# Zeroing of the count row in the first block, and the placement of the tile search and near gather in the node block

A Trainium2 kernel in raw Bass, reviewed for correctness before it was run.

## The reference

~~~python
import numpy as np
import jax
import jax.numpy as jnp
def _softmax(x, axis=-1):
    return jax.nn.softmax(x, axis=axis)
def _gelu(x):
    return jax.nn.gelu(x, approximate=True)
def _silu(x):
    return jax.nn.silu(x)
def _sigmoid(x):
    return jax.nn.sigmoid(x)
def _layernorm(x, axis=-1, eps=1e-05):
    m = jnp.mean(x, axis=axis, keepdims=True)
    v = jnp.var(x, axis=axis, keepdims=True)
    return (x - m) / jnp.sqrt(v + eps)
def _scatter_add(tgt, idx, src, axis=0):
    return tgt.at[idx].add(src)
def _segment_sum(src, seg, n):
    return jax.ops.segment_sum(src, seg, n)
kernel_name = 'mk_gnn_resnorm_d2_gnn_r8_58814a'
def setup_inputs(seed: int=0):
    np.random.seed(seed)
    _w = jnp.asarray
    def _rec_inputs():
        import jax
        import jax.numpy as jnp
        _gk = jax.random.key(seed)
        x = -0.0001006 + 1 * jax.random.normal(jax.random.fold_in(_gk, 1), (6250, 96), jnp.float32)
        src = jax.random.randint(jax.random.fold_in(_gk, 2), (100000,), 0, 6250, jnp.int32)
        dst = jax.random.randint(jax.random.fold_in(_gk, 3), (100000,), 0, 6250, jnp.int32)
        _o = jnp.argsort(dst, stable=True)
        src = src[_o]
        dst = dst[_o]
        edge_attr_96 = 5.93493e-05 + 1.00006 * jax.random.normal(jax.random.fold_in(_gk, 11), (100000, 96), jnp.float32)
        return (x, src, dst, edge_attr_96)
    x, src, dst, edge_attr_96 = _rec_inputs()
    def _L0_gnn_setup():
        import jax, jax.numpy as jnp
        import numpy as np
        N_NODES = 6250
        N_EDGES = 100000
        NIN = 96
        NOUT = 96
        key = jax.random.key(seed)
        ks = jax.random.split(key, 10)
        s = 1.0 / np.sqrt(NIN)
        so = 1.0 / np.sqrt(NOUT)
        return {'x': jax.random.normal(ks[0], (N_NODES, NIN), dtype=jnp.float32), 'edge_index': jax.random.randint(ks[1], (2, N_EDGES), 0, N_NODES, dtype=jnp.int64), 'edge_attr': jax.random.normal(ks[2], (N_EDGES, NIN), dtype=jnp.float32), 'W_edge': jax.random.uniform(ks[3], (NIN, NIN), jnp.float32, -s, s), 'b_edge': jax.random.uniform(ks[4], (NIN,), jnp.float32, -s, s), 'eps': jnp.zeros((), dtype=jnp.float32), 'W1': jax.random.uniform(ks[5], (NOUT, NIN), jnp.float32, -s, s), 'b1': jax.random.uniform(ks[6], (NOUT,), jnp.float32, -s, s), 'W2': jax.random.uniform(ks[7], (NOUT, NOUT), jnp.float32, -so, so), 'b2': jax.random.uniform(ks[8], (NOUT,), jnp.float32, -so, so)}
    _L0_gnn_all = _L0_gnn_setup()
    _L0_gnn_in = {k: v for k, v in _L0_gnn_all.items() if k in ('W_edge', 'b_edge', 'eps', 'W1', 'b1', 'W2', 'b2')}
    del _L0_gnn_all
    def _L1_gnn_setup():
        import jax, jax.numpy as jnp
        import numpy as np
        N = 6250
        E = 100000
        D_IN = 96
        D_OUT = 96
        ALPHA = 0.5
        key = jax.random.key(seed)
        k1, k2, k3, k4, k5, k6 = jax.random.split(key, 6)
        x = jax.random.normal(k1, (N, D_IN), dtype=jnp.float32)
        edge_index = jax.random.randint(k2, (2, E), 0, N, dtype=jnp.int32)
        s = 1.0 / np.sqrt(D_IN)
        W_sd = jax.random.uniform(k3, (D_OUT, D_IN), jnp.float32, -s, s)
        b_sd = jax.random.uniform(k4, (D_OUT,), jnp.float32, -s, s)
        W_ds = jax.random.uniform(k5, (D_OUT, D_IN), jnp.float32, -s, s)
        b_ds = jax.random.uniform(k6, (D_OUT,), jnp.float32, -s, s)
        return {'x': x, 'W_sd': W_sd, 'b_sd': b_sd, 'W_ds': W_ds, 'b_ds': b_ds, 'edge_index': edge_index}
    _L1_gnn_all = _L1_gnn_setup()
    _L1_gnn_in = {k: v for k, v in _L1_gnn_all.items() if k in ('W_sd', 'b_sd', 'W_ds', 'b_ds')}
    del _L1_gnn_all
    return {'x': x, 'src': src, 'dst': dst, 'edge_attr_96': edge_attr_96, 'L0_gnn_W_edge': _L0_gnn_in['W_edge'], 'L0_gnn_b_edge': _L0_gnn_in['b_edge'], 'L0_gnn_eps': _L0_gnn_in['eps'], 'L0_gnn_W1': _L0_gnn_in['W1'], 'L0_gnn_b1': _L0_gnn_in['b1'], 'L0_gnn_W2': _L0_gnn_in['W2'], 'L0_gnn_b2': _L0_gnn_in['b2'], 'L1_gnn_W_sd': _L1_gnn_in['W_sd'], 'L1_gnn_b_sd': _L1_gnn_in['b_sd'], 'L1_gnn_W_ds': _L1_gnn_in['W_ds'], 'L1_gnn_b_ds': _L1_gnn_in['b_ds']}
def reference(x, src, dst, edge_attr_96, L0_gnn_W_edge, L0_gnn_b_edge, L0_gnn_eps, L0_gnn_W1, L0_gnn_b1, L0_gnn_W2, L0_gnn_b2, L1_gnn_W_sd, L1_gnn_b_sd, L1_gnn_W_ds, L1_gnn_b_ds):
    import jax
    import jax.numpy as jnp
    def _L0_gnn_ref(x, edge_index, edge_attr, W_edge, b_edge, eps, W1, b1, W2, b2):
        import jax, jax.numpy as jnp
        import numpy as np
        N_NODES = 6250
        N_EDGES = 100000
        NIN = 96
        NOUT = 96
        ea = edge_attr @ W_edge.T + b_edge
        src, dst = (edge_index[0], edge_index[1])
        msg = jax.nn.relu(x[src] + ea)
        aggr = jax.ops.segment_sum(msg, dst, num_segments=N_NODES)
        h = (1.0 + eps) * x + aggr
        h = jax.nn.relu(h @ W1.T + b1)
        return h @ W2.T + b2
    def _L1_gnn_ref(x, W_sd, b_sd, W_ds, b_ds, edge_index):
        import jax, jax.numpy as jnp
        import numpy as np
        N = 6250
        E = 100000
        D_IN = 96
        D_OUT = 96
        ALPHA = 0.5
        row, col = (edge_index[0], edge_index[1])
        ones = jnp.ones(row.shape, x.dtype)
        out_deg = jax.ops.segment_sum(ones, row, num_segments=N)
        in_deg = jax.ops.segment_sum(ones, col, num_segments=N)
        out_is = jnp.where(out_deg > 0, jax.lax.rsqrt(out_deg), 0.0)
        in_is = jnp.where(in_deg > 0, jax.lax.rsqrt(in_deg), 0.0)
        val = out_is[row] * in_is[col]
        agg = jax.ops.segment_sum(val[:, None] * x[col], row, num_segments=N)
        agg_t = jax.ops.segment_sum(val[:, None] * x[row], col, num_segments=N)
        return ALPHA * (agg @ W_sd.T + b_sd) + (1.0 - ALPHA) * (agg_t @ W_ds.T + b_ds)
    edge_index = jnp.stack([src, dst])
    x = _layernorm(x + _L0_gnn_ref(x, edge_index, edge_attr_96, L0_gnn_W_edge, L0_gnn_b_edge, L0_gnn_eps, L0_gnn_W1, L0_gnn_b1, L0_gnn_W2, L0_gnn_b2), axis=-1)
    x = _layernorm(x + _L1_gnn_ref(x, L1_gnn_W_sd, L1_gnn_b_sd, L1_gnn_W_ds, L1_gnn_b_ds, edge_index), axis=-1)
    return x
_drawn_inputs = setup_inputs
def setup_inputs(seed=0):
    import zlib
    import numpy as np
    out = dict(_drawn_inputs(seed))
    spreads = {}
    factors = {'L0_gnn_b1': 4.973}
    for name, (base, spread) in spreads.items():
        noise = np.random.default_rng([zlib.crc32(name.encode()), seed]).standard_normal(out[name].shape)
        drawn = base * np.exp(spread * noise) if base else spread * noise
        out[name] = jnp.asarray(drawn.astype(out[name].dtype))
    for name, factor in factors.items():
        out[name] = (out[name] * factor).astype(out[name].dtype)
    return out
~~~

## The kernel before

This version passed the check below.

Parts that the change does not touch are left out, as marked.

~~~python
from contextlib import ExitStack
import concourse.bass as bass
from concourse import mybir
F32, F16, I32 = mybir.dt.float32, mybir.dt.float16, mybir.dt.int32
ALU, ACT, AX = mybir.AluOpType, mybir.ActivationFunctionType, mybir.AxisListType
N, E, D = 6250, 100000, 96
P = 128
B = 125
NB = N // B
HT = 8
CH = -(-E // (2 * HT * P))
TILES = 2 * HT * CH
TC = -(-TILES // P)
TT = TC * P
W = 32
ACCW = N + W + 6
G = 5
NG = N // G
GC = -(-NG // P)
GW = G * NB
PAIRS = 25
STRIPS = NG // (2 * PAIRS)
SW = 2 * B
STEP = 8
NEAR = (TT * P - P) // STEP + 1
SCALE = 1024.0
EPS = 1e-5
# ... lines 28 to 61 left out
def gnn(nc, x, xT, dst_t, near, dst_et, src_et, src_gather, eaT, weT, w1T, b1, w2T, eps, wsdT, wdsT, bsd, bds, out):
    nc.disable_value_cache = True
    whole = ExitStack()
    def sb_in(scope):
        return lambda name, shape, dt: scope.enter_context(nc.sbuf_tensor(name, shape, dt))
    def ps_in(scope):
        return lambda name, shape, dt: scope.enter_context(nc.psum_tensor(name, shape, dt))
    def sem(name):
        return whole.enter_context(nc.semaphore(name))
    with whole:
        sb = sb_in(whole)
        carrier = {e: sem(f"carrier_{e}") for e in ("pool", "dve")}
        acc = sb("acc", [P, max(ACCW, NB * 2 * D)], F32)
        X = sb("X", [B, NB, D], F32)
        rounds = sb("rounds", [1, 2], I32)
# ... lines 77 to 95 left out
        sb = sb_in(layer0)
        dloc = sb("dloc", [P, TILES], F32)
        hi_et = sb("hi_et", [P, TILES], F16)
        lo_et = sb("lo_et", [P, TILES], F16)
        iotaw = sb("iotaw", [P, W], F32)
        first = sb("first", [1, TILES], I32)
        di = sb("di", [P, TT], I32)
        qi = sb("qi", [P, TILES], I32)
        wide = sb("wide", [P, 4, P], F32)
        cols = sb("cols", [P, 2 * TC], F32)
        row = sb("row", [P, 2 * TC, P], F32)
        up_i = sb("up_i", [P, TT], I32)
        up = sb("up", [P, TT], F32)
        down = sb("down", [P, TT], F32)
        reach = [sb(f"reach{k}", [P, TT], F32) for k in range(2)]
        thr_i = sb("thr_i", [P, GC], I32)
        ends = sb("ends", [P, 2, GC], F32)
        we = sb("we", [D + 1, D], F32)
        ea = [sb(f"ea{h}", [D + 1, HT * P], F32) for h in range(2)]
        idx = [sb(f"idx{h}", [P, HT], I32) for h in range(2)]
        msg = [sb(f"msg{k}", [P, 4, D + 1], F32) for k in range(4)]
        s_we, s_one = sem("s_we"), sem("s_one")
        X_BLOCKS = 10
        s_x2 = [sem(f"s_x2{b}") for b in range(0, NB, X_BLOCKS)]
        ea_in = [sem(f"ea_in{h}") for h in range(2)]
        idx_in = [sem(f"idx_in{h}") for h in range(2)]
        xg_in = [sem(f"xg_in{k}") for k in range(4)]
        def load_sources(sp, h, i):
            sp.dma_start(idx[h][:, :], src_gather[bass.ds(i * 2 + h, 1), :, :].rearrange("a p t -> (a p) t")).then_inc(idx_in[h], 16)
        def load_attributes(sp, h, i):
            sp.dma_start(ea[h][0:D, :], eaT[:, bass.ds(i * (2 * HT * P) + h * HT * P, HT * P)]).then_inc(ea_in[h], 16)
        def gather_sources(k):
            h, q = divmod(k, 2)
            for j in range(4):
                nc.gpsimd.indirect_dma_start(out=msg[k][:, j, 0:D], out_offset=None, in_=x[:, :],
                                             in_offset=bass.IndirectOffsetOnAxis(ap=idx[h][:, 4 * q + j:4 * q + j + 1], axis=0)
                                             ).then_inc(xg_in[k], 16)
        tmin = row[:, 0:TC, :].rearrange("p c t -> p (c t)")
        tmax = row[:, TC:2 * TC, :].rearrange("p c t -> p (c t)")
        def high(dve, link, s, q):
            link(nc.vector.tensor_scalar(q, s, 8389.0, None, ALU.mult))
            link(nc.vector.tensor_scalar(q, q, 20, None, ALU.arith_shift_right))
        def rows(dve, link, k0, k1, s_wide, s_row, pr):
            for k in range(k0, k1):
                if k - k0 >= 4:
                    dve.wait_ge(s_row, k - k0 - 3)
                nc.vector.tensor_scalar(wide[:, k % 4, :], ones[:, :], cols[:, k:k + 1], None, ALU.mult).then_inc(s_wide, 1)
            for n, k in enumerate(range(k0, k1, 4)):
                m = min(4, k1 - k)
                dve.wait_ge(s_row, k - k0 + m)
                link(nc.vector.tensor_copy(row[:, k:k + m, :], pr[n][:, 0:m, :]))
        def row_products(pe, k0, k1, s_wide, s_row, pr):
            for k in range(k0, k1):
                pe.wait_ge(s_wide, k - k0 + 1)
                nc.tensor.matmul(pr[(k - k0) // 4][:, (k - k0) % 4, :], wide[:, k % 4, :], ident[:, :],
                                 start=True, stop=True).then_inc(s_row, 1)
        with ExitStack() as scope:
            sb, ps = sb_in(scope), ps_in(scope)
            dei = sb("dei", [P, TILES], I32)
            sei = sb("sei", [P, TILES], I32)
            key_i = sb("key_i", [P, GW], I32)
            epsc = sb("epsc", [D, 1], F32)
            eps1 = sb("eps1", [D, 1], F32)
            pr = [ps(f"pr{i}", [P, 4, P], F32) for i in range(4)]
            s_di, s_dei, s_sei, s_x, s_eps, s_b = sem("s_di"), sem("s_dei"), sem("s_sei"), sem("s_x"), sem("s_eps"), sem("s_b")
            s_const, s_id, s_wide, s_row, s_v, s_e1, s_acc = (sem("s_const"), sem("s_id"), sem("s_wide"), sem("s_row"),
                                                              sem("s_v"), sem("s_e1"), sem("s_acc"))
            block = scope.enter_context(nc.Block())
            @block.sync
            def _(sp):
                for h in range(2):
                    load_sources(sp, h, 0)
                sp.dma_start(di[:, :].rearrange("p (c e) -> p c e", c=TC), dst_t.rearrange("(c p) e -> p c e", p=P)).then_inc(s_di, 16)
                sp.dma_start(sei[:, :], src_et).then_inc(s_sei, 16)
                sp.dma_start(dei[:, :], dst_et).then_inc(s_dei, 16)
                sp.dma_start(we[:, :], weT).then_inc(s_we, 16)
                sp.dma_start(epsc[:, :], eps.broadcast_to([D, 1])).then_inc(s_eps, 16)
                sp.dma_start(acc[0:D, 0:N], xT).then_inc(s_x, 16)
                sp.dma_start(bias[0][:, :], bsd.broadcast_to([B, D])).then_inc(s_b, 16)
                sp.dma_start(bias[1][:, :], bds.broadcast_to([B, D])).then_inc(s_b, 16)
                for h in range(2):
                    load_attributes(sp, h, 0)
                sp.wait_ge(s_b, 32)
            @block.gpsimd
            def _(pool):
                nc.gpsimd.memset(ident[:, :], 0.0).then_inc(s_id, 1)
                nc.gpsimd.memset(ident16[:, :], 0.0).then_inc(s_id, 1)
                nc.gpsimd.memset(ones[:, :], 1.0).then_inc(s_const, 1)
                pool.wait_ge(s_id, 2)
                for m in (ident, ident16):
                    nc.gpsimd.affine_select(out=m[:, :], in_=m[:, :], compare_op=ALU.not_equal, fill=1.0, base=0,
                                            pattern=[[-1, P]], channel_multiplier=1).then_inc(s_id, 1)
                nc.gpsimd.iota(up_i[:, :], pattern=[[1, TT]], base=0, channel_multiplier=0).then_inc(s_const, 1)
                nc.gpsimd.iota(thr_i[:, :], pattern=[[G * P, GC]], base=0, channel_multiplier=G).then_inc(s_const, 1)
                nc.gpsimd.iota(key_i[:, :], pattern=[[1, NB], [NB, G]], base=1, channel_multiplier=0).then_inc(s_const, 1)
                pool.wait_ge(s_const, 4)
                nc.gpsimd.memset(acc[D:D + 1, 0:ACCW], 0.0)
                for k in range(4):
                    if k % 2 == 0:
                        pool.wait_ge(idx_in[k // 2], 16)
                    gather_sources(k)
            @block.tensor
            def _(pe):
                pe.wait_ge(s_id, 4)
                row_products(pe, 0, 2 * TC, s_wide, s_row, pr)
            @block.scalar
            def _(act):
                act.wait_ge(s_eps, 16)
                nc.scalar.activation(eps1[:, :], epsc[:, :], ACT.Copy, bias=1.0).then_inc(s_e1, 1)
                act.wait_ge(s_e1, 1)
                act.wait_ge(s_x, 16)
                nc.scalar.activation(acc[0:D, 0:N], acc[0:D, 0:N], ACT.Copy, scale=eps1[:, :]).then_inc(s_acc, 1)
            @block.vector
            def _(dve):
                made = [0]
                def link(ins):
                    made[0] += 1
                    ins.then_inc(s_v, 1)
                    dve.wait_ge(s_v, made[0])
                nc.vector.memset(acc[0:D, N:ACCW], 0.0)
                for h in range(2):
                    nc.vector.memset(ea[h][D:D + 1, :], 1.0).then_inc(s_one, 1)
                for k in range(4):
                    nc.vector.memset(msg[k][:, :, D:D + 1], 1.0)
                dve.wait_ge(s_di, 16)
                for k, op in enumerate((ALU.min, ALU.max)):
                    link(nc.vector.tensor_reduce(cols[:, k * TC:(k + 1) * TC], di[:, :].rearrange("p (c e) -> p c e", c=TC), AX.X, op))
                dve.wait_ge(s_const, 1)
                rows(dve, link, 0, 2 * TC, s_wide, s_row, pr)
                dve.wait_ge(s_sei, 16)
                q = qi[:, :]
                high(dve, link, sei[:, :], q)
                nc.vector.tensor_copy(hi_et[:, :], q)
                nc.vector.scalar_tensor_tensor(out=lo_et[:, :], in0=q, scalar=-float(B), in1=sei[:, :], op0=ALU.mult, op1=ALU.add)
                dve.wait_ge(s_dei, 16)
                nc.vector.tensor_tensor(dloc[:, :], dei[:, :], tmin[:, 0:TILES], ALU.subtract)
                nc.vector.tensor_copy(first[:, :], tmin[0:1, 0:TILES])
                dve.wait_ge(s_const, 4)
                nc.vector.tensor_copy(iota16[:, :], up_i[:, 0:B])
                nc.vector.tensor_copy(iotaw[:, :], up_i[:, 0:W])
                nc.vector.tensor_copy(keytab[:, :], key_i[:, :])
                nc.vector.tensor_copy(thr[:, 0, :], thr_i[:, :])
                nc.vector.tensor_scalar(thr[:, 1, :], thr_i[:, :], float(G - 1), None, ALU.add)
                nc.vector.tensor_scalar(mask[:, :], thr_i[:, :], float(N), None, ALU.is_lt)
                nc.vector.tensor_scalar(down[:, :], up_i[:, :], -1.0, float(TT), ALU.mult, ALU.add)
                nc.vector.tensor_scalar(up[:, :], up_i[:, :], 1.0, None, ALU.add)
                link(nc.vector.tensor_tensor(reach[0][0:1, :], tmax[0:1, :], tmin[0:1, :], ALU.subtract))
                nc.vector.tensor_copy(ruler[:, 0, :], down[:, TT - P:TT])
                nc.vector.tensor_copy(ruler[:, 1, :], up[:, 0:P])
                link(nc.vector.tensor_reduce(rnf[:, 0:1], reach[0][0:1, :], AX.X, ALU.max))
                link(nc.vector.tensor_scalar(rni[:, 0:1], rnf[:, 0:1], float(W), None, ALU.add))
                link(nc.vector.tensor_scalar(rounds[:, 0:1], rni[:, 0:1], W.bit_length() - 1, None, ALU.arith_shift_right))
        with ExitStack() as scope:
            sb, ps = sb_in(scope), ps_in(scope)
            win = [sb(f"win{q}", [P, 4, W], F32) for q in range(2)]
            lo1 = [sb(f"lo1{q}", [P, 4, B], F16) for q in range(2)]
            hi1 = [sb(f"hi1{q}", [P, 4, NB], F16) for q in range(2)]
            pm = [bank(ps, f"pm{q}")[:, 0:4 * D].rearrange("p (j f) -> p j f", j=4) for q in range(2)]
            pw = [bank(ps, f"pw{q}")[0:D + 1, 0:4 * W].rearrange("p (j w) -> p j w", j=4) for q in range(2)]
            pd = [bank(ps, f"pd{h}")[0:B, 0:NB] for h in range(2)]
            CREDIT = 2
            prod_done = [sem(f"prod_done{q}") for q in range(2)]
            sum_done = [sem(f"sum_done{q}") for q in range(2)]
            relu_done = [sem(f"relu_done{q}") for q in range(2)]
            hot_done = [sem(f"hot_done{q}") for q in range(2)]
            seg_done = [sem(f"seg_done{q}") for q in range(2)]
            added, s_rnd = sem("added"), sem("s_rnd")
            block = scope.enter_context(nc.Block())
            def count(eng):
                return eng.value_load(rounds[0:1, 0:1], min_val=1, max_val=N)
            def quarter(n, h):
                return n * 2 + (h + 1 + CREDIT)
            @block.sync
            def _(sp):
                def step(r, i):
                    n = sp.snap(r * CH + i)
                    for h in range(2):
                        sp.wait_ge(sum_done[1], quarter(n - 1, h))
                        load_sources(sp, h, i)
                        sp.wait_ge(prod_done[1], quarter(n - 1, h))
                        load_attributes(sp, h, i)
                rnds = count(sp)
                with sp.Fori(0, rnds) as r:
                    with sp.Fori(1, CH) as i:
                        step(r, i)
                    with sp.If(sp.snap(rnds - r - 1)):
                        step(sp.snap(r + 1), 0)
            @block.gpsimd
            def _(pool):
                def step(r, i):
# ... lines 286 to 340 left out
            def _(dve):
# ... lines 342 to 344 left out
                def steps(r, i):
# ... lines 346 to 348 left out
                    def onehots(k):
                        t0, q = i * (2 * HT) + 4 * k, k % 2
                        for table, ruler, hot, w in ((dloc, iotaw, win, W), (lo_et, iota16, lo1, B), (hi_et, iota16, hi1, NB)):
                            last = nc.vector.tensor_tensor(
                                hot[q][:, :, :], ruler[:, 0:w].unsqueeze(1).broadcast_to([P, 4, w]),
                                table[:, bass.ds(t0, 4)].unsqueeze(2).broadcast_to([P, 4, w]), ALU.is_equal)
                        last.then_inc(hot_done[q], 1)
                    def add_source(k):
# ... lines 357 to 359 left out
                    def accumulate(k):
                        h, q = divmod(k, 2)
                        dve.wait_ge(seg_done[q], quarter(n, h))
                        for j in range(4):
                            a = acc[0:D + 1, bass.ds(node[4 * k + j], W)]
                            nc.vector.tensor_tensor(a, a, pw[q][:, j, :], ALU.add).then_inc(added, 1)
                            hold(dve, carrier["dve"], added, n * 18 + (4 * k + j + 1 + h))
# ... lines 367 to 376 left out
                with dve.Fori(0, count(dve)) as r:
                    EV = 3 + 4 * GC
# ... lines 379 to 401 left out
        with ExitStack() as scope:
# ... lines 403 to 405 left out
            deg_rows = layer0.enter_context(nc.sbuf_tensor("deg_rows", [NB, B], F32))
            dg = layer0.enter_context(nc.sbuf_tensor("dg", [B, 2, NB], F32))
            dmax = layer0.enter_context(nc.sbuf_tensor("dmax", [B, 2, NB], F32))
            droot = layer0.enter_context(nc.sbuf_tensor("droot", [B, 2, NB], F32))
            dtmp = layer0.enter_context(nc.sbuf_tensor("dtmp", [B, 2, NB], F32))
            block = scope.enter_context(nc.Block())
            @block.sync
            def _(sp):
                sp.dma_start(deg_rows[:, :], acc[D:D + 1, 0:N].rearrange("o (b p) -> o b p", p=B)).then_inc(t_din, 16)
            @block.tensor
            def _(pe):
# ... lines 417 to 426 left out
                    made[0] += 1
                    ins.then_inc(t_v, 1)
                    dve.wait_ge(t_v, made[0])
                link(nc.vector.tensor_scalar(tile_f[:, 0, :], ends[:, 0, :], -1.0, float(TT), ALU.mult, ALU.add))
                link(nc.vector.tensor_scalar(tile_f[:, 0, :], tile_f[:, 0, :], float(TT - 1), None, ALU.min))
                link(nc.vector.tensor_scalar(tile_f[:, 1, :], ends[:, 1, :], -1.0, 0.0, ALU.add, ALU.max))
                for e in range(2):
                    nc.vector.tensor_copy(tile_i[:, e, :], tile_f[:, e, :])
                dve.wait_ge(t_deg, 1)
                link(nc.vector.tensor_copy(ideg[:, :], pdeg[0:B, 0:NB]))
                for k, deg in enumerate((odeg, ideg)):
                    link(nc.vector.tensor_scalar(dg[:, k, :], deg[:, :], 1.0, None, ALU.min))
                    link(nc.vector.tensor_scalar(dmax[:, k, :], deg[:, :], 1.0, None, ALU.max))
                dve.sem_inc(t_sq, 1)
                dve.wait_ge(t_sq, 2)
                link(nc.vector.reciprocal(droot[:, :, :], droot[:, :, :]))
                link(nc.vector.tensor_tensor(dtmp[:, :, :], droot[:, :, :], droot[:, :, :], ALU.mult))
                link(nc.vector.tensor_tensor(dtmp[:, :, :], dtmp[:, :, :], dmax[:, :, :], ALU.mult))
                link(nc.vector.tensor_scalar(dtmp[:, :, :], dtmp[:, :, :], -0.5, 1.5, ALU.mult, ALU.add))
                link(nc.vector.tensor_tensor(droot[:, :, :], droot[:, :, :], dtmp[:, :, :], ALU.mult))
                link(nc.vector.scalar_tensor_tensor(out=scl[:, :, :], in0=droot[:, :, :], scalar=SCALE, in1=dg[:, :, :],
                                                    op0=ALU.mult, op1=ALU.mult))
                link(nc.vector.tensor_scalar(coef[:, :, :], scl[:, :, :], 0.5 / SCALE / SCALE, None, ALU.mult))
                link(nc.vector.tensor_tensor(bias[0][:, :], bias[0][:, :], bias[1][:, :], ALU.add))
                link(nc.vector.tensor_scalar(bias[0][:, :], bias[0][:, :], 0.5, None, ALU.mult))
        layer0.close()
        edges = whole.enter_context(nc.sbuf_tensor("edges", [P, GC, 2, P], I32))
        near_in = sem("near_in")
        def gather_near(pool):
            for c in range(GC):
                nc.gpsimd.indirect_dma_start(out=edges[:, c, :, :].rearrange("p d e -> p (d e)"), out_offset=None, in_=near[:, :],
                                             in_offset=bass.IndirectOffsetOnAxis(ap=nidx[:, c:c + 1], axis=0)).then_inc(near_in, 16)
        yz = [whole.enter_context(nc.sbuf_tensor(f"yz{k}", [B, NB, 2 * D], F16)) for k in range(2)]
        chunks = [(c, min(4, NB - c)) for c in range(0, NB, 4)]
        with ExitStack() as scope:
            sb, ps = sb_in(scope), ps_in(scope)
            w1 = sb("w1", [D, D], F32)
            b1c = sb("b1c", [D, 1], F32)
            w2 = sb("w2", [D + 1, D], F32)
            CW = 4 * B
            h1 = [sb(f"h1{k}", [D + 1, CW], F32) for k in range(2)]
            norm = norm_buffers(sb, "m")
            wp = sb("wp", [D, 2, D], F32)
            xt = [sb(f"xt{k}", [D, CW], F32) for k in range(2)]
            ts = [sb(f"ts{k}", [B, 2, 4, D], F32) for k in range(4)]
            tile_dst = sb("tile_dst", [P, 2, GC, P], I32)
            hits = sb("hits", [P, GC, P], F32)
            edge = sb("edge", [P, 2, GC], F32)
            reach = sb("reach", [P, 1], F32)
            reach_w = sb("reach_w", [P, P], F32)
            ph_bank = bank(ps, "ph")
            ph = ph_bank[0:D, 0:CW]
            po = [bank(ps, f"po{k}")[0:B, :].rearrange("p (j f) -> p j f", j=4) for k in range(2)]
            pxt = bank(ps, "pxt")[0:D, 0:CW]
            pp = [ps(f"pp{k}", [P, 2, 512], F32)[0:B, :, 0:4 * D].rearrange("p a (j d f) -> p a j d f", j=2, d=2) for k in range(2)]
            s_w, s_h, s_hr, s_o, s_oa, s_v3, s_on, s_hi, s_lo = (sem("m_w"), sem("m_h"), sem("m_hr"), sem("m_o"), sem("m_oa"),
                                                                 sem("m_v"), sem("m_on"), sem("m_hi"), sem("m_lo"))
            s_sq, s_sr, s_nm, s_ap = sem("m_sq"), sem("m_sr"), sem("m_nm"), sem("m_ap")
            s_t, s_xt, s_pp, s_ts = sem("m_t"), sem("m_xt"), sem("m_pp"), sem("m_ts")
            t_in, t_near, t_reach, t_row = [sem(f"t_in{e}") for e in range(2)], sem("t_near"), sem("t_reach"), sem("t_row")
            last_k = len(chunks) - 1
            SEARCH = 4
            block = scope.enter_context(nc.Block())
            @block.sync
            def _(sp):
                sp.dma_start(w1[:, :], w1T).then_inc(s_w, 16)
                sp.dma_start(w2[:, :], w2T).then_inc(s_w, 16)
                sp.dma_start(b1c[:, :], b1).then_inc(s_w, 16)
                sp.dma_start(wp[:, 0, :], wdsT).then_inc(s_w, 16)
                sp.dma_start(wp[:, 1, :], wsdT).then_inc(s_w, 16)
                xb = x.rearrange("(b p) f -> p b f", p=B)
                for b in range(0, NB, X_BLOCKS):
                    sp.dma_start(X[:, b:b + X_BLOCKS, :], xb[:, b:b + X_BLOCKS, :]).then_inc(s_x2[b // X_BLOCKS], 16)
                sp.wait_ge(s_w, 80)
            @block.gpsimd
            def _(pool):
                for e in range(2):
                    for c in range(GC):
                        nc.gpsimd.indirect_dma_start(out=tile_dst[:, e, c, :], out_offset=None, in_=dst_t[:, :],
                                                     in_offset=bass.IndirectOffsetOnAxis(ap=tile_i[:, e, c:c + 1], axis=0)).then_inc(t_in[e], 16)
                pool.wait_ge(t_near, 1)
                gather_near(pool)
                for k, (b0, nb) in enumerate(chunks):
                    pool.wait_ge(s_t, k + 1)
                    xb = X[:, b0:b0 + nb, :]
                    nc.gpsimd.tensor_tensor(xb, xb, bias[0][:, :].unsqueeze(1).broadcast_to([B, nb, D]), ALU.add)
                    for d in range(2):
                        pool.wait_ge(s_hi, 2 * k + d + 1)
                        nc.gpsimd.tensor_tensor(yz[d][:, b0:b0 + nb, D:2 * D], ts[k % 4][:, d, 0:nb, :], yz[d][:, b0:b0 + nb, 0:D],
                                                ALU.subtract).then_inc(s_lo, 1)
            @block.tensor
            def _(pe):
                pe.wait_ge(s_w, 80)
                pe.wait_ge(s_on, 2)
                def up_product(k):
                    b0, nb = chunks[k]
                    if k >= 1:
                        pe.wait_ge(s_hr, k)
                    nc.tensor.matmul(ph[:, 0:nb * B], w1[:, :], acc[0:D, b0 * B:(b0 + nb) * B], start=True, stop=True).then_inc(s_h, 1)
                def down_product(k):
                    pe.wait_ge(s_hr, k + 1)
                    if k >= 2:
                        pe.wait_ge(s_oa, k - 1)
                    for j in range(chunks[k][1]):
                        last = nc.tensor.matmul(po[k % 2][:, j, 0:D], h1[k % 2][:, j * B:(j + 1) * B], w2[:, :], start=True, stop=True)
                    last.then_inc(s_o, 1)
                def turn(k):
                    b0, nb = chunks[k]
                    pe.wait_ge(s_ap, k + 1)
                    if k >= 1:
                        pe.wait_ge(s_xt, k)
                    for j in range(nb):
                        last = nc.tensor.transpose(pxt[:, j * B:(j + 1) * B], X[:, b0 + j, :], ident[0:B, 0:B])
                    last.then_inc(s_t, 1)
                def project(k):
                    pe.wait_ge(s_xt, k + 1)
                    if k >= 2:
                        pe.wait_ge(s_ts, 2 * (k - 1))
                    for j in range(chunks[k][1]):
                        last = nc.tensor.matmul(pp[k % 2][:, j // 2, j % 2, :, :], xt[k % 2][:, j * B:(j + 1) * B], wp[:, :, :],
                                                start=True, stop=True)
                    last.then_inc(s_pp, 1)
                up_product(0)
                up_product(1)
                for k in range(len(chunks) + 2):
                    if k <= last_k:
                        down_product(k)
                    if k >= 2:
                        turn(k - 2)
                    if k + 2 <= last_k:
                        up_product(k + 2)
                    if k == last_k:
                        pe.wait_ge(t_reach, 1)
                        pe.wait_ge(s_hr, last_k + 1)
                        nc.tensor.matmul(ph_bank[:, 0:P], reach_w[:, :], ident[:, :], start=True, stop=True).then_inc(t_row, 1)
                    if k >= 2:
                        project(k - 2)
            @block.scalar
            def _(act):
                act.wait_ge(s_w, 80)
                def up_relu(k):
                    nb = chunks[k][1]
                    act.wait_ge(s_h, k + 1)
                    if k >= 2:
                        act.wait_ge(s_o, k - 1)
                    nc.scalar.activation(h1[k % 2][0:D, 0:nb * B], ph[:, 0:nb * B], ACT.Relu, bias=b1c[:, :]).then_inc(s_hr, 1)
                def keep_turned(k):
                    nb = chunks[k][1]
                    act.wait_ge(s_t, k + 1)
                    if k >= 2:
                        act.wait_ge(s_pp, k - 1)
                    nc.scalar.activation(xt[k % 2][:, 0:nb * B], pxt[:, 0:nb * B], ACT.Copy).then_inc(s_xt, 1)
                def high_halves(k):
                    b0, nb = chunks[k]
                    for d in range(2):
                        act.wait_ge(s_ts, 2 * k + d + 1)
                        nc.scalar.activation(yz[d][:, b0:b0 + nb, 0:D], ts[k % 4][:, d, 0:nb, :], ACT.Copy).then_inc(s_hi, 1)
                up_relu(0)
                up_relu(1)
# ... lines 586 to 600 left out
            def _(dve):
# ... lines 602 to 606 left out
                def scaled(k):
# ... lines 608 to 611 left out
                    for d in range(2):
                        nc.vector.tensor_tensor(ts[k % 4][:, d, 0:nb, :].rearrange("p (a j) f -> p a j f", j=2), pp[k % 2][:, 0:nb // 2, :, d, :],
                                                scl[:, d, b0:b0 + nb].rearrange("p (a j) -> p a j", j=2).unsqueeze(3).broadcast_to([B, nb // 2, 2, D]),
                                                ALU.mult).then_inc(s_ts, 1)
                def search(part):
                    if part < 2:
                        e, op = part, (ALU.is_ge, ALU.is_le)[part]
                        dve.wait_ge(t_in[e], 16 * GC)
                        link(nc.vector.tensor_tensor(hits[:, :, :], tile_dst[:, e, :, :], thr[:, e, :].unsqueeze(2).broadcast_to([P, GC, P]), op))
                        link(nc.vector.tensor_tensor(hits[:, :, :], hits[:, :, :], ruler[:, e, :].unsqueeze(1).broadcast_to([P, GC, P]), ALU.mult))
                        link(nc.vector.tensor_reduce(edge[:, e, :], hits[:, :, :], AX.X, ALU.max))
                        return
# ... lines 624 to 629 left out
                    link(nc.vector.tensor_scalar(nidx[:, :], nidx[:, :], float(NEAR - 1), None, ALU.min))
                    dve.sem_inc(t_near, 1)
                    link(nc.vector.scalar_tensor_tensor(out=edge[:, 1, :], in0=nidx[:, :], scalar=-float(STEP), in1=edge[:, 1, :],
                                                        op0=ALU.mult, op1=ALU.add))
# ... lines 634 to 638 left out
                for k, (b0, nb) in enumerate(chunks):
# ... lines 640 to 645 left out
                    if k >= 3:
                        scaled(k - 3)
                    if SEARCH <= k < SEARCH + 3:
                        search(k - SEARCH)
                    inverse_root(nc, dve, link, norm, k, b0, nb, s_sr, s_nm)
                dve.wait_ge(t_row, 1)
# ... lines 652 to 656 left out
        z, y = yz
        agg = acc[0:B, 0:NB * 2 * D].rearrange("p (b f) -> p b f", b=NB)
        RING = 5
        LEAD = 3
        START = 64
        with ExitStack() as scope:
            sb, ps = sb_in(scope), ps_in(scope)
            T = [sb(f"T{k}", [B, NB, SW], F16) for k in range(2)]
# ... lines 665 to 672 left out
            KO = [sb(f"KO{k}", [P, 2, GW], F16) for k in range(RING)]
            LO = [sb(f"LO{k}", [P, 2, B], F16) for k in range(RING)]
            TX = [sb(f"TX{k}", [B, 2, 2, B], F16) for k in range(2)]
# ... lines 676 to 706 left out
            RP = STRIPS * PAIRS
# ... lines 708 to 714 left out
            def strips(eng, step):
# ... lines 716 to 721 left out
                step(None, STRIPS - 1, 1)
            @block.gpsimd
            def _(pool):
                pool.sem_inc(y_in, START)
                pool.sem_inc(pool_hot, START)
                nc.gpsimd.memset(agg[:, :, :], 0.0).then_inc(g_zero, 1)
                with pool.Fori(0, count(pool)) as r:
                    def step(b, u, k):
# ... lines 730 to 733 left out
                        for p in range(PAIRS):
                            hold(pool, carrier["pool"], built, done(b_at + (p - RING)))
                            nc.gpsimd.tensor_scalar(LO[p % RING][:, 1, :], iota16[:, :], los[k][:, 2 * p + 1:2 * p + 2],
                                                    None, ALU.is_equal).then_inc(pool_hot, 1)
                            if p == PAIRS // 2:
                                lag = 1 if isinstance(b, int) and b == 0 else 2
                                hold(pool, carrier["pool"], summed, done(r * RP + (b * PAIRS - lag * PAIRS + PAIRS - 1)))
                                nc.gpsimd.tensor_copy(yst[k][:, :, :], y[:, bass.ds(b * 2, 2), :]).then_inc(y_in, 1)
                    strips(pool, step)
                    hold(pool, carrier["pool"], keyed, r + 1)
                    gather_near(pool)
                    hold(pool, carrier["pool"], near_in, r * (16 * GC) + 32 * GC)
            @block.tensor
# ... lines 747 to 807 left out
            def _(act):
# ... lines 809 to 811 left out
                with act.Fori(0, count(act)) as r:
                    for n, (b, c0, m, d) in enumerate(turns):
                        act.wait_ge(flipped, r * len(turns) + (n + 1))
                        nc.scalar.activation((keyt, lot)[d][:, c0 * P:(c0 + m) * P].rearrange("p (c e) -> p c e", e=P),
                                             b[:, 0:m, :], ACT.Copy).then_inc(tabled, 1)
                    def step(b, u, k):
                        if b is not None:
# ... lines 819 to 821 left out
                        for p in range(PAIRS):
                            if u is not None:
                                act.wait_ge(turned, done(u_at + p))
                                act.wait_ge(summed, done(u_at + (p - before(p))))
                                nc.scalar.activation(TX[p % 2][:, :, :, 0:B], px[p % 2][:, :, :, 0:B], ACT.Copy).then_inc(held, 1)
                            if b is not None:
                                act.wait_ge(built, done(b_at + p))
                                nc.scalar.activation(T[k][:, :, 2 * G * p:2 * G * (p + 1)].rearrange("s h (g d) -> s g h d", g=2),
                                                     pt[p % 2][:, :, :].rearrange("s g (h d) -> s g h d", h=NB), ACT.Copy).then_inc(kept, 1)
                        if u is not None:
                            act.wait_ge(at_done, done(r * STRIPS + u))
                            act.wait_ge(at_kept, done(r * STRIPS + u - 1))
                            nc.scalar.activation(cz[:, :, :], pa, ACT.Copy).then_inc(at_held, 1)
                    strips(act, step)
            @block.vector
            def _(dve):
                for s in (hot, added, at_kept):
                    dve.sem_inc(s, START)
                STEPS = 6
                with dve.Fori(0, count(dve)) as r:
# ... lines 842 to 847 left out
                    dve.wait_ge(near_in, r * (16 * GC) + 16 * GC)
                    nc.vector.tensor_tensor(keyf[:, :, :], dst_e, thr[:, 0, :].unsqueeze(2).broadcast_to([P, GC, P]), ALU.subtract)
                    high(dve, link, src_e, qn[:, :, :])
                    nc.vector.scalar_tensor_tensor(out=lof[:, :, :], in0=qn[:, :, :], scalar=-float(B), in1=src_e, op0=ALU.mult, op1=ALU.add)
# ... lines 852 to 910 left out
        with ExitStack() as scope:
# ... lines 912 to 918 left out
            def _(sp):
# ... lines 920 to 923 left out
                sp.wait_ge(f_out, 16 * len(wide_chunks))
            @block.gpsimd
            def _(pool):
                for b0, nb in wide_chunks:
                    a = agg[:, b0:b0 + nb, 0:D]
                    nc.gpsimd.tensor_tensor(a, a, agg[:, b0:b0 + nb, D:2 * D], ALU.add).then_inc(f_h, 1)
            @block.scalar
            def _(act):
# ... lines 932 to 953 left out
def kernel(x, src, dst, edge_attr_96, L0_gnn_W_edge, L0_gnn_b_edge, L0_gnn_eps, L0_gnn_W1, L0_gnn_b1, L0_gnn_W2, L0_gnn_b2,
# ... lines 955 to 990 left out
    args = [nc.dram_tensor("in_" + k, a.shape, mybir.dt.from_np(a.dtype), kind="ExternalInput").ap() for k, a in arrays.items()]
    out = nc.dram_tensor("out", (N, D), F32, kind="ExternalOutput").ap()
# ... lines 993 to 996 left out
~~~

## The change

The change takes the long one-partition clear of `acc`'s row `D` off GpSimd and gives it to ScalarE, which copies a broadcast one-element zero that VectorE memsets first. GpSimd can then begin the source gathers without waiting for its own iotas. In the node block the edge-range search moves two chunks earlier. GpSimd handles the first two chunks before it waits for the search and issues `gather_near`, so the bias adds and low halves start sooner.

~~~diff
--- before.py
+++ after.py
@@ -153,8 +153,10 @@
             sb, ps = sb_in(scope), ps_in(scope)
             dei = sb("dei", [P, TILES], I32)
             sei = sb("sei", [P, TILES], I32)
             key_i = sb("key_i", [P, GW], I32)
+            zero = sb("zero", [P, 1], F32)
+            s_zero = sem("s_zero")
             epsc = sb("epsc", [D, 1], F32)
             eps1 = sb("eps1", [D, 1], F32)
             pr = [ps(f"pr{i}", [P, 4, P], F32) for i in range(4)]
             s_di, s_dei, s_sei, s_x, s_eps, s_b = sem("s_di"), sem("s_dei"), sem("s_sei"), sem("s_x"), sem("s_eps"), sem("s_b")
@@ -187,10 +189,8 @@
                                             pattern=[[-1, P]], channel_multiplier=1).then_inc(s_id, 1)
                 nc.gpsimd.iota(up_i[:, :], pattern=[[1, TT]], base=0, channel_multiplier=0).then_inc(s_const, 1)
                 nc.gpsimd.iota(thr_i[:, :], pattern=[[G * P, GC]], base=0, channel_multiplier=G).then_inc(s_const, 1)
                 nc.gpsimd.iota(key_i[:, :], pattern=[[1, NB], [NB, G]], base=1, channel_multiplier=0).then_inc(s_const, 1)
-                pool.wait_ge(s_const, 4)
-                nc.gpsimd.memset(acc[D:D + 1, 0:ACCW], 0.0)
                 for k in range(4):
                     if k % 2 == 0:
                         pool.wait_ge(idx_in[k // 2], 16)
                     gather_sources(k)
@@ -199,8 +199,10 @@
                 pe.wait_ge(s_id, 4)
                 row_products(pe, 0, 2 * TC, s_wide, s_row, pr)
             @block.scalar
             def _(act):
+                act.wait_ge(s_zero, 1)
+                nc.scalar.activation(acc[D:D + 1, 0:ACCW], zero[D:D + 1, :].broadcast_to([1, ACCW]), ACT.Copy)
                 act.wait_ge(s_eps, 16)
                 nc.scalar.activation(eps1[:, :], epsc[:, :], ACT.Copy, bias=1.0).then_inc(s_e1, 1)
                 act.wait_ge(s_e1, 1)
                 act.wait_ge(s_x, 16)
@@ -212,8 +214,9 @@
                     made[0] += 1
                     ins.then_inc(s_v, 1)
                     dve.wait_ge(s_v, made[0])
                 nc.vector.memset(acc[0:D, N:ACCW], 0.0)
+                nc.vector.memset(zero[:, :], 0.0).then_inc(s_zero, 1)
                 for h in range(2):
                     nc.vector.memset(ea[h][D:D + 1, :], 1.0).then_inc(s_one, 1)
                 for k in range(4):
                     nc.vector.memset(msg[k][:, :, D:D + 1], 1.0)
@@ -484,9 +487,9 @@
             s_sq, s_sr, s_nm, s_ap = sem("m_sq"), sem("m_sr"), sem("m_nm"), sem("m_ap")
             s_t, s_xt, s_pp, s_ts = sem("m_t"), sem("m_xt"), sem("m_pp"), sem("m_ts")
             t_in, t_near, t_reach, t_row = [sem(f"t_in{e}") for e in range(2)], sem("t_near"), sem("t_reach"), sem("t_row")
             last_k = len(chunks) - 1
-            SEARCH = 4
+            SEARCH = 2
             block = scope.enter_context(nc.Block())
             @block.sync
             def _(sp):
                 sp.dma_start(w1[:, :], w1T).then_inc(s_w, 16)
@@ -503,11 +506,12 @@
                 for e in range(2):
                     for c in range(GC):
                         nc.gpsimd.indirect_dma_start(out=tile_dst[:, e, c, :], out_offset=None, in_=dst_t[:, :],
                                                      in_offset=bass.IndirectOffsetOnAxis(ap=tile_i[:, e, c:c + 1], axis=0)).then_inc(t_in[e], 16)
-                pool.wait_ge(t_near, 1)
-                gather_near(pool)
                 for k, (b0, nb) in enumerate(chunks):
+                    if k == SEARCH:
+                        pool.wait_ge(t_near, 1)
+                        gather_near(pool)
                     pool.wait_ge(s_t, k + 1)
                     xb = X[:, b0:b0 + nb, :]
                     nc.gpsimd.tensor_tensor(xb, xb, bias[0][:, :].unsqueeze(1).broadcast_to([B, nb, D]), ALU.add)
                     for d in range(2):
~~~

## The check

The check is the build for the chip, then a run in the instruction-level simulator with its race detector on. The run must end, and the outputs must be finite and agree with the reference within bounds. The ways it can end:

A. it passes
B. a data race: two accesses to the same memory (SBUF, PSUM or DRAM) that nothing orders, a PSUM bank conflict among them
C. a semaphore race: a wait that different increments can meet, or an increment or clear that is not ordered with a wait and can change what the wait sees
D. deadlock or hang: instructions wait on each other for ever, whether the build finds the cycle, the simulator stops, or the run times out
E. NaN or inf turns up in an output or on the way
F. wrong values: finite, but they differ from the reference by more than the check allows
G. a read of memory that was never written or still holds another tile's data, or an access out of bounds
H. the build refuses the kernel: no space, an operand or instruction that the hardware rules do not allow, or a check of the builder such as low-precision accumulation
I. the chip stops the program with an error

## The review, before the run

**Row clear, ordering.** VectorE does `memset(zero[:, :], 0.0).then_inc(s_zero, 1)` with no wait ahead of it. ScalarE waits `s_zero` ≥ 1 and writes `acc[D:D+1, 0:ACCW]`. That is one increment against one wait, so there is no cycle.

The other writers of `acc` in this block stay on partitions 0..95. They are the `xT` DMA, the eps scaling and the VectorE memset of columns `N:ACCW`. Row 96 has one writer.

The new write has no increment of its own, and neither did the GpSimd memset it replaces. It is followed on the same engine by `s_e1` and `s_acc`, and the scaled rows 0..95 already had to reach block two from ScalarE. Whatever ordered those (block end, or later ScalarE semaphores) covers row 96 as well.

**Row clear, shape and values.** ACCW = 6250+32+6 = 6288, and `acc` is 9600 wide. The input `[1,1]` broadcasts to `[1,6288]`, the same shape as the output, with step 0 along the free dim. Partition 96 is a quadrant start. The Trainium skill's ScalarE page allows a free dim of 64K in SBUF. Copy with default bias and scale gives 0, and `zero` is written on all partitions, so no NaN is read.

**Removed `pool.wait_ge(s_const, 4)`.** The gathers need only `idx_in`, which is still awaited. The iota outputs are read by VectorE behind its own `s_const` ≥ 4. The gathers write `msg` columns 0:D and the VectorE memset writes column D, so they are disjoint.

**Space.** The change adds four bytes per partition in a scope far from the SBUF peak, and one semaphore. The visible code holds fewer than the 256 on the core, of which some are reserved.

**Search earlier on VectorE.** There are 13 chunks. `search(0..2)` now runs at k = 2, 3, 4 instead of 4, 5, 6. Its `t_in` inputs come from gathers that GpSimd issues before any wait. `thr` and `ruler` come from block one. Its links are counted in Python order. The product on `reach_w` stays at `last_k`, behind `t_reach`.

**Deadlock, the place that deserves the least trust.** GpSimd now does chunks 0 and 1, then waits `t_near`.
- Chunk 1 needs `s_t` ≥ 2 and `s_hi` ≥ 4, hence `scaled(1)`, which VectorE runs at k = 3+1 = 4, just ahead of `search(2)`.
- `t_near` needs VectorE to reach k = 4.
- In the old code GpSimd did no chunk until VectorE reached k = 6, so no engine needs a GpSimd chunk to get that far.
- `ts` has four slots, so the first reuse is `scaled(4)` at k = 7, needing chunk 0. Chunk 2 is needed only at `scaled(6)`, k = 9, long after `t_near`.

No cycle closes.

**Ordering the old wait might have supplied.** Chunks 0 and 1 no longer sit behind `t_near`. For X, the transposes read it after `s_ap`, and GpSimd adds `bias[0]` after `s_t` ≥ k+1. For `yz` and `ts`, `s_hi` ≥ 2k+d+1 covers both the scaled values and the high half. Late chunks such as 10 always relied on exactly these waits, since `t_near` at k = 6 said nothing about them. The pattern is uniform per chunk, so the early chunks are equally ordered.

**Near gather.** `nidx` is linked before `dve.sem_inc(t_near, 1)`, and the later `edge` update only reads it. `gather_near` is still called exactly once in this block, at k == 2, so `near_in` gains 16·GC = 160. Block five's waits `r * (16 * GC) + 16 * GC` and `+ 32 * GC` still match. `edges` has its own allocation.

**Numerics.** Arithmetic is unchanged.

The residual doubt lies in the unseen lines of the VectorE and ScalarE loops of the node block, such as a late read of X for an early chunk, and in the builder's view of the broadcast input.

Chances: A 88%, B 4%, C 1%, D 2%, E 0.5%, F 1%, G 1%, H 2%, I 0.5%.

Forecast: A

## The result

The version passed the check.

## Which parts matter

Each of these was run through the same check:

- the change without its part at lines 191 to 192 (from `pool.wait_ge(s_const, 4)`) of the kernel before: failed with a data race ("RaceCondition: Single-core race (core 0) / WRITE(acc) without proper synchronization with prior op WRITE(acc) which is Activation instruction #1, but this WRITE is only synchronized with Activation instructions through #0. / Prior Instruction I-166 : ACT Activation wait:S[s_zero]>=1 out=[dt.float32@acc_set+921600:[[9600, 1], [1, 6288]]] in=[dt.float32@zero_set+96:[[1, 1], [0, 6288]], 0, 1, 0] func=ActivationFunctionType.Copy ")
- the change without its part at lines 216 to 216 (from `for h in range(2):`) of the kernel before: deadlocked ("DeadlockException: Deadlock detected! / simulate(): machine quiescent with 7 timeline(s) still parked — deadlock: /   core 0 I-164: parked on SemWait { wait: SyncWait { sync_type: semaphore, id: 117, ant_name: Some("s_zero"), wait_mode: sem_ge_imm, wait_value: Some(1), wait_reg: None }, receive_overhead_ns: 8 }")
- the change without its part at lines 507 to 510 (from `pool.wait_ge(t_near, 1)`) of the kernel before: passed the check

## Why

**Row D of `acc` has a single writer.** After the change only ScalarE writes that row in the first block. The tool text of the first run shows the access: it starts at `acc_set+921600`, which is 96 · 9600, so partition 96. It covers `[1, 6288]`, and 6250 + 32 + 6 = 6288. The input `zero_set+96:[[1, 1], [0, 6288]]` is the element of partition 96 read 6288 times.

The other `acc` writers in that block name `acc[0:D, ...]`, which is partitions 0 to 95: the `xT` load, the eps scaling and the VectorE memset.

**The removed memset had to go.** With `pool.wait_ge(s_const, 4)` and the GpSimd memset left in, the run failed with a data race of WRITE on WRITE to `acc`, against the ScalarE copy that waits on `s_zero`. All four increments of `s_const` (the memset of `ones` and three iotas) come from GpSimd, so that wait says nothing about ScalarE. Both writers store zero, and the detector still refuses the pair.

That run kept the wait and the memset together. It does not price the wait alone. The full version, which passed, shows that the gathers do not need the `s_const` wait.

**The seed of zero is published before it is read.** In the code the ScalarE block opens with `act.wait_ge(s_zero, 1)`. The only increment stands later, in the VectorE block: `nc.vector.memset(zero[:, :], 0.0).then_inc(s_zero, 1)`, after one memset and no wait. So ScalarE waits for VectorE, and VectorE waits for nobody before it releases. With that memset left out nobody releases the wait, and the run deadlocked with the `s_zero` wait parked.

**The search and the near gather.** `search(2)` is the last part, so `dve.sem_inc(t_near, 1)` now happens at k = SEARCH + 2 = 4. On GpSimd, `pool.wait_ge(t_near, 1)` now stands behind chunks 0 and 1. Chunk 1 needs `s_hi` ≥ 4 and so `scaled(1)`, which VectorE runs at k = 4 ahead of `search(2)`.

`ts` has four slots, so the first reuse is `scaled(4)` at k = 7. VectorE therefore has no `ts` slot to wait for on its way to `t_near`. The old version, which passed, reached k = 6 before any GpSimd chunk, so no unprinted wait stands in the way either, and no cycle closes.

The run that kept the wait and `gather_near` ahead of the loop, with SEARCH = 2, also passed. The new place is therefore not needed for a right result. Whether it saves time is not shown.

**A slip in the count, not run.** With the wait ahead of the loop and SEARCH = 5, `search(2)` would fall at k = 7, behind `scaled(4)`. If `scaled` waits for GpSimd to free the `ts` slot, VectorE would wait on chunk 0, while GpSimd, held at `t_near` before chunk 0, would wait on VectorE. That wait in `scaled` would stand in lines that are left out above.

**Near counts.** `gather_near` still runs once in this block, at k == 2, and adds 16 · GC = 160 to `near_in`. The waits of the last edge block start from that number.

**What stays open.** What orders the ScalarE write of row 96 before its readers in the second block was not traced here. The pass shows that some order exists, not which line gives it. The third run had, in the node block, the new SEARCH value alone; the new place of the wait with the old value was not run.

## On a chip

The pass settles order and values in the simulator but no time on a chip, and no timing is shown. The Trainium skill's SBUF page says that a VectorE instruction with two SBUF inputs and a GpSimd instruction that reads SBUF block each other, so GpSimd's adds on chunks 0 and 1 may now delay VectorE, or be delayed, at another moment than before.

## The review in hindsight

The forecast was right. Two steps decided it. The first was the list of writers by partition, ending in "Row 96 has one writer"; the run that kept the GpSimd memset failed in exactly the way a second writer would.

The second was the walk by loop index, which placed `search(2)` at k = 4 and the first `ts` reuse at k = 7. Together with the remark that the old code did no GpSimd chunk until VectorE reached k = 6, it showed that VectorE needs no GpSimd chunk before it raises `t_near`. The passing run with the wait ahead of the loop fits that count: there no chunk is done before VectorE raises `t_near` at k = 4.

The review also counted "one increment against one wait" for `s_zero`, and the run without the VectorE memset shows how much hangs on that one line. For the readers of row 96 it argued from the neighbouring rows 0..95; it left the ordering line open with "Whatever ordered those". No real flaw.

## What to carry to other kernels

When a clear moves to another engine, check that the old writer is gone: two engines that both write zero to the same bytes are still a data race if nothing orders them. Check also that the semaphore which starts the new writer has an increment on an engine that can reach it without waiting for the new writer; with that increment missing, the run deadlocked. When a wait moves inside a loop, write down the trip at which each side raises and needs the semaphore, and compare it with the first trip that reuses a buffer slot.
